# A change to a kernel

A Trainium2 kernel in raw Bass. Each change is traced through the code before it is run; then its result is given, and at the end why.

## The inputs

The reference program's inputs, by name, type and shape:

~~~text
x: float32 [1250, 128]
src: int32 [20000]
dst: int32 [20000]
edge_attr_50: float32 [20000, 50]
edge_weight: float32 [20000]
L0_gnn_f_w0: float32 [50, 128]
L0_gnn_f_b0: float32 [128]
L0_gnn_f_w1: float32 [128, 128]
L0_gnn_f_b1: float32 [128]
L0_gnn_f_w2: float32 [128, 128]
L0_gnn_f_b2: float32 [128]
L0_gnn_f_w3: float32 [128, 128]
L0_gnn_f_b3: float32 [128]
L0_gnn_lin1_w: float32 [128, 128]
L0_gnn_lin2_w: float32 [128, 128]
L0_gnn_lin2_b: float32 [128]
L0_gnn_lin_w: float32 [128, 128]
L0_gnn_lin_b: float32 [128]
~~~

## The kernel

This version passes the check below. Parts that the changes do not touch are left out, as marked.

~~~python
from contextlib import ExitStack
import concourse.bass as bass
from concourse import mybir
NODES, EDGES, FEAT, EDGE_FEAT = 1250, 20000, 128, 50
CUTOFF = 10.0
PI = 3.141592653589793
LN_EPS = 1e-5
TILE = 125
TILES = EDGES // TILE
TILES_PER_GROUP = 4
GROUP = TILE * TILES_PER_GROUP
GROUPS = EDGES // GROUP
PAIRS = GROUPS // 2
PAIR_TILES = 2 * TILES_PER_GROUP
ROWS = 128
NODE_CHUNKS = -(-NODES // ROWS)
NODES_PAD = NODE_CHUNKS * ROWS
FULL_CHUNKS = NODES // ROWS
REST = NODES - FULL_CHUNKS * ROWS
WINDOW = 64
MAX_PASSES = -(-NODES // WINDOW)
LAST_WINDOW = 2 * WINDOW
AGG_COLS = NODES + LAST_WINDOW
ODD_BASE = 64
RAW_GROUPS = 2
LN_STEPS = 8
GATHER_SLOTS = 8
TURN_PAIRS = 4
TURNS = PAIRS // TURN_PAIRS
LAST_TURN = TURNS - 1
LOAD_TURNS = PAIRS // 2
PICK_TILE = TILES_PER_GROUP - 1
FIRST_PICK = 3
PICKS = PAIRS - 1 - FIRST_PICK
def gathers_of(g):
    return TILES_PER_GROUP - (g % 2 and FIRST_PICK <= g // 2 < PAIRS - 1)
def uses_through(k):
    return k // TURN_PAIRS + (k % TURN_PAIRS > 0)
def gnn_layer(nc, lin1_xT, x_nodes, srcT, edge_tables, picked_src, dst_groups, edge_attrT, w_mlp, w_node, biases, row_b3, out):
    fp32 = mybir.dt.float32
    int32 = mybir.dt.int32
    bf16 = mybir.dt.bfloat16
    fp16 = mybir.dt.float16
    ALU = mybir.AluOpType
    ACT = mybir.ActivationFunctionType
    AX_X = mybir.AxisListType.X
    GELU = ACT.Gelu_apprx_tanh
    with ExitStack() as ctx:
        def sb(name, shape, dt=fp32):
            return ctx.enter_context(nc.sbuf_tensor(name, shape, dt))
        def sem(name):
            return ctx.enter_context(nc.semaphore(name))
        lin1_xT_sb = sb("lin1_xT_sb", [FEAT, FEAT + NODES_PAD])
        w_mlp_sb = sb("w_mlp_sb", [FEAT, 4, FEAT])
        w_node_sb = sb("w_node_sb", [FEAT, 2, FEAT])
        biases_sb = sb("biases_sb", [FEAT, 5])
        row_b3_sb = sb("row_b3_sb", [TILE, FEAT])
        xT_biased = sb("xT_biased", [FEAT, NODES_PAD])
        x_redo = sb("x_redo", [FEAT, LAST_WINDOW])
        xf_sb = sb("xf_sb", [ROWS, NODE_CHUNKS, FEAT])
        xf_dram = nc.dram_tensor("xf_dram", [NODES, FEAT], fp32, kind="Internal").ap()
# ... lines 62 to 74 left out
        lo_hi = sb("lo_hi", [GROUPS, 2])
        ident = sb("ident", [ROWS, ROWS])
        ones = sb("ones", [GROUPS, ROWS])
        diag = sb("diag", [GROUPS, 2, GROUPS])
        iota_i = sb("iota_i", [ROWS, MAX_PASSES * WINDOW], int32)
        iota_f = sb("iota_f", [ROWS, MAX_PASSES * WINDOW])
        lo_row = sb("lo_row", [1, GROUPS])
        last_lo = sb("last_lo", [ROWS, 1])
# ... lines 83 to 104 left out
        messages = sb("messages", [TILE, 4, TILES_PER_GROUP, FEAT])
        hit = sb("hit", [TILE, PAIR_TILES, WINDOW])
        onehot = sb("onehot", [TILE, 2, PAIR_TILES, WINDOW])
        hit_last = sb("hit_last", [TILE, PAIR_TILES, LAST_WINDOW])
        onehot_last = sb("onehot_last", [TILE, PAIR_TILES, LAST_WINDOW])
        aggT = sb("aggT", [FEAT, AGG_COLS])
        picked_i = sb("picked_i", [1, PICKS * TILE], int32)
# ... lines 112 to 117 left out
        nodeT = sb("nodeT", [FEAT, NODES_PAD])
        redoT = sb("redoT", [FEAT, LAST_WINDOW])
        stats = sb("stats", [ROWS, NODE_CHUNKS + 1, 6])
        mean_var = sb("mean_var", [ROWS, NODE_CHUNKS + 1, 2])
# ... lines 122 to 125 left out
        normed = sb("normed", [ROWS, NODE_CHUNKS, FEAT])
        normed_redo = sb("normed_redo", [LAST_WINDOW, FEAT])
        def bank(name):
            return ctx.enter_context(nc.psum_tensor(name, [128, 512], fp32))
# ... lines 130 to 139 left out
        out_bank = (ps23[1], ps_pick, ps1[0][:, 2 * FEAT:4 * FEAT])
        redo_bank = ps1[1][:, 0:LAST_WINDOW]
        out_redo = ps23[0][0:LAST_WINDOW, 0:FEAT]
        columns_bank = ps_agg[0:TILE, LAST_WINDOW:LAST_WINDOW + WINDOW]
        cut_from = LAST_WINDOW + WINDOW
        cut_bank = ps_agg[0:TILE, cut_from:cut_from + TILES]
        last_columns = ps_agg[0:TILE, cut_from + TILES:cut_from + TILES + LAST_WINDOW]
        def out_rows_of(c):
            k = c // 4
            return out_bank[k][:, (c - 4 * k) * FEAT:(c - 4 * k + 1) * FEAT]
# ... lines 150 to 197 left out
        last_base_ready = sem("last_base_ready")
        hit_done = sem("hit_done")
        message_done = sem("message_done")
        group_begun = sem("group_begun")
        scatter_done = sem("scatter_done")
# ... lines 203 to 214 left out
        node_gelu_done = sem("node_gelu_done")
        node3_done = sem("node3_done")
        ln_step = sem("ln_step")
        var_done = sem("var_done")
# ... lines 219 to 227 left out
        def _(sp):
            def load_edges(pair, slot):
                for b in range(2):
                    sp.dma_start(edge_in[b * ODD_BASE:b * ODD_BASE + EDGE_FEAT, slot, :],
                                 edge_attrT[bass.ds(pair, 1), b, :, :].rearrange("o f e -> (o f) e"))\
                        .then_inc(edge_loaded[slot], 16)
            sp.dma_start(src_idx[:, :], srcT).then_inc(src_loaded, 16)
            sp.dma_start(lin1_xT_sb[:, 0:x_split], lin1_xT[:, 0:x_split]).then_inc(x_first_loaded, 16)
            sp.dma_start(lin1_xT_sb[:, x_split:FEAT + NODES], lin1_xT[:, x_split:FEAT + NODES])\
                .then_inc(x_second_loaded, 16)
            sp.dma_start(tables[:, :, :], edge_tables).then_inc(tables_loaded, 16)
            load_edges(0, 0)
            load_edges(1, 1)
            xf_rows = xf_dram[0:FULL_CHUNKS * ROWS, :].rearrange("(c p) f -> p c f", p=ROWS)
            for k, (c0, c1) in enumerate(chunk_cuts):
                sp.wait_ge(xf_copied, k + 1)
                full = min(c1, FULL_CHUNKS)
                sp.dma_start(xf_rows[:, c0:full, :], xf_sb[:, c0:full, :]).then_inc(xf_stored, 16)
            sp.dma_start(xf_dram[FULL_CHUNKS * ROWS:NODES, :], xf_sb[0:REST, FULL_CHUNKS, :]).then_inc(xf_stored, 16)
            sp.wait_ge(passes_ready, 1)
            passes = sp.value_load(passes_i[0:1, 0:1], min_val=1, max_val=MAX_PASSES)
            sp.wait_ge(last_base_ready, 1)
            out_rows = out[0:FULL_CHUNKS * ROWS, :].rearrange("(c p) f -> p c f", p=ROWS)
            with sp.Fori(0, passes) as r:
                redo_row = sp.value_load(redo_col[0:1, bass.ds(r, 1)], min_val=0, max_val=NODES - LAST_WINDOW)
                with sp.Fori(0, LOAD_TURNS) as j:
                    next_even = sp.snap((j * 2 + 2) % PAIRS)
                    next_odd = sp.snap((j * 2 + 3) % PAIRS)
                    sp.wait_ge(l1_done, r * GROUPS + j * 4 + 2)
                    load_edges(next_even, 0)
                    sp.wait_ge(l1_done, r * GROUPS + j * 4 + 4)
                    load_edges(next_odd, 1)
                for k, (c0, c1) in enumerate(pieces):
                    sp.wait_ge(normed_done[k], r + 1)
                    full = min(c1, FULL_CHUNKS)
                    sp.dma_start(out_rows[:, c0:full, :], normed[:, c0:full, :]).then_inc(out_stored, 16)
                sp.dma_start(out[FULL_CHUNKS * ROWS:NODES, :], normed[0:REST, FULL_CHUNKS, :]).then_inc(out_stored, 16)
                sp.wait_ge(redo_normed, r + 1)
                sp.wait_ge(out_stored, r * 80 + 64)
                sp.sem_inc(pass_closed, 1)
                sp.dma_start(out[bass.ds(redo_row, LAST_WINDOW), :], normed_redo[:, :]).then_inc(out_stored, 16)
            for q in range(2):
                sp.wait_ge(edge_loaded[q], passes * (32 * LOAD_TURNS) + 32)
                sp.sem_inc(loads_drained, 1)
            sp.wait_ge(out_stored, passes * 80)
            sp.sem_inc(loads_drained, 1)
        @block.gpsimd
        def _(pool):
            nc.gpsimd.iota(iota_i[:, :], pattern=[[1, MAX_PASSES * WINDOW]], base=0, channel_multiplier=0)\
                .then_inc(consts_ready, 1)
            nc.gpsimd.memset(ones[:, :], 1.0).then_inc(consts_ready, 1)
            nc.gpsimd.memset(ident[:, :], 0.0).then_inc(consts_ready, 1)
            nc.gpsimd.iota(node_ids_i[:, :], pattern=[[ROWS, NODE_CHUNKS]], base=0, channel_multiplier=1)\
                .then_inc(consts_ready, 1)
            pool.wait_ge(consts_ready, 4)
            nc.gpsimd.affine_select(out=ident[:, :], in_=ident[:, :], compare_op=ALU.not_equal, fill=1.0,
                                    base=0, pattern=[[-1, ROWS]], channel_multiplier=1).then_inc(consts_ready, 1)
            pool.wait_ge(src_loaded, 16)
            for g in range(RAW_GROUPS):
                for t in range(TILES_PER_GROUP):
                    tile = g * TILES_PER_GROUP + t
                    nc.gpsimd.indirect_dma_start(
                        out=raw_x[:, g, t, :], out_offset=None, in_=x_nodes[:, :],
                        in_offset=bass.IndirectOffsetOnAxis(ap=src_idx[:, tile:tile + 1], axis=0),
                    ).then_inc(raw_landed[g], 16)
            pool.wait_ge(passes_ready, 1)
            passes = pool.value_load(passes_i[0:1, 0:1], min_val=1, max_val=MAX_PASSES)
            pool.wait_ge(xf_stored, 64)
            with pool.Fori(0, passes) as r:
                for g in range(RAW_GROUPS, GROUPS):
                    b = g % GATHER_SLOTS
                    ahead = g - (GATHER_SLOTS - 1) - (GATHER_SLOTS if g // 2 == TURN_PAIRS else 0)
                    pool.wait_ge(message_done, r * GROUPS + (message_credit + ahead))
                    pool.sem_inc(group_begun, 1)
                    for t in range(gathers_of(g)):
                        tile = g * TILES_PER_GROUP + t
                        nc.gpsimd.indirect_dma_start(
                            out=gathered[0:TILE, b, t, :], out_offset=None, in_=xf_dram[:, :],
                            in_offset=bass.IndirectOffsetOnAxis(ap=src_idx[0:TILE, tile:tile + 1], axis=0),
                        ).then_inc(gather_landed[b] if g < GROUPS - 1 else last_landed[t], 16)
        @block.scalar
        def _(act):
# ... lines 310 to 315 left out
            nc.scalar.activation(cosine[:, :], clamped[:, :], ACT.Sin, bias=half_pi[:, 0:1],
                                 scale=-PI / CUTOFF).then_inc(cosine_ready, 1)
            for k, (c0, c1) in enumerate(chunk_cuts):
                act.wait_ge(xf_product, k + 1)
                nc.scalar.activation(xf_sb[:, c0:c1, :], xf_bank[k][:, 0:(c1 - c0) * FEAT]
                                     .rearrange("p (c f) -> p c f", f=FEAT), ACT.Copy).then_inc(xf_copied, 1)
            nc.scalar.activation(act_scratch[:, 0:1], half_pi[:, 0:1], GELU)
            act.dma_start(w_node_sb[:, :, :], w_node).then_inc(late_loaded, 16)
            def gelu(out_ap, in_ap, layer, done):
                if layer is None:
                    nc.scalar.activation(out_ap, in_ap, GELU).then_inc(done, 1)
                else:
                    nc.scalar.activation(out_ap, in_ap, GELU, bias=biases_sb[:, layer:layer + 1]).then_inc(done, 1)
            act.wait_ge(w_loaded, 48)
            def gelu1(before, p, b):
                act.wait_ge(l1_done, before * (2 * TURN_PAIRS) + (2 * p + b + 1))
                gelu(h1[:, b, :], ps1[b][:, 0:GROUP], 0, act1_done)
            def gelu2(before, p, b):
                act.wait_ge(l2_done, before * (2 * TURN_PAIRS) + (2 * p + b + 1))
                gelu(h2[:, b, :], ps23[b][:, 0:GROUP], 1, act2_done)
            def gelu3(before, p, b):
                act.wait_ge(l3_done, before * (2 * TURN_PAIRS) + (2 * p + b + 1))
                gelu(h3[:, b, :], ps23[b][:, 0:GROUP], 2, act3_done)
            def gelu4(before, p, b):
                act.wait_ge(bias4_done, before * (2 * TURN_PAIRS) + (2 * p + b + bias4_credit + 1))
                slot = (2 * p + b) % 4
                gelu(h4[:, slot, :, :], pre4[:, slot, :, :], None, act4_done)
            def copy_raw(r, g):
                act.wait_ge(raw_turned, r * RAW_GROUPS + g + 1)
                nc.scalar.activation(raw_xT[:, g, :], ps_raw[g][:, :], ACT.Copy).then_inc(raw_copied, 1)
# ... lines 346 to 350 left out
            with act.Fori(0, passes) as r:
# ... lines 352 to 358 left out
                def pair(before, p):
                    gelu4(before, p - 1, 0)
                    gelu2(before, p, 0)
                    gelu2(before, p, 1)
                    gelu4(before, p - 1, 1)
                    gelu1(before, p + 1, 0)
                    gelu1(before, p + 1, 1)
                    if p == 1:
                        copy_raw(r, 0)
                        copy_raw(r, 1)
                    elif p == 3:
                        nc.scalar.activation(xT_biased[:, :], xT_sb, ACT.Identity, bias=biases_sb[:, 4:5])\
                            .then_inc(x_biased, 1)
                        act.wait_ge(last_base_ready, 1)
                        redo = act.value_load(redo_col[0:1, bass.ds(r, 1)], min_val=0, max_val=NODES - LAST_WINDOW)
                        nc.scalar.activation(x_redo[:, :], lin1_xT_sb[:, bass.ds(redo + FEAT, LAST_WINDOW)], ACT.Identity,
                                             bias=biases_sb[:, 4:5]).then_inc(x_biased, 1)
                    gelu3(before, p, 0)
                    gelu3(before, p, 1)
                for p in range(1, 2 * TURN_PAIRS):
                    pair(first, p)
                with act.Fori(1, LAST_TURN) as j:
                    for p in (4, 5, 6, 7):
                        pair(r * TURNS + j, p)
                last = r * TURNS + LAST_TURN
                gelu4(last, 3, 0)
                gelu4(last, 3, 1)
                def node_gelu(k):
                    n0, n1 = pieces[k][0] * ROWS, pieces[k][1] * ROWS
                    act.wait_ge(node2_done, r * 4 + (k + 1))
                    gelu(nodeT[:, n0:n1], node_bank[k][:, 0:n1 - n0], 3, node_gelu_done)
                def root(k, c0, c1):
                    act.wait_ge(var_done, r * 4 + (k + 1))
                    nc.scalar.activation(std[:, c0:c1].rearrange("p (c o) -> p c o", o=1), mean_var[:, c0:c1, 1:2],
                                         ACT.Sqrt, bias=eps[:, 0:1]).then_inc(std_done, 1)
                node_gelu(0)
# ... lines 395 to 405 left out
                act.wait_ge(node2_done, r * 4 + 4)
                gelu(redoT[:, :], redo_bank, 3, node_gelu_done)
                nc.scalar.activation(act_scratch[:, 1:2], half_pi[:, 0:1], ACT.Sqrt)
                root(3, NODE_CHUNKS, NODE_CHUNKS + 1)
                act.sem_inc(pass_closed, 1)
        @block.tensor
        def _(pe):
            pe.wait_ge(pad_zeroed, 1)
            for k, (c0, c1) in enumerate(chunk_cuts):
                if k == 0:
                    pe.wait_ge(x_first_loaded, 16)
                if k == 1:
                    pe.wait_ge(x_second_loaded, 16)
                for c in range(c0, c1):
                    last = nc.tensor.matmul(xf_bank[k][:, (c - c0) * FEAT:(c - c0 + 1) * FEAT],
                                            xT_sb[:, c * ROWS:(c + 1) * ROWS], lin1_sb, start=True, stop=True)
                last.then_inc(xf_product, 1)
            pe.wait_ge(consts_ready, 5)
            pe.wait_ge(diag_ready, 2)
            nc.tensor.matmul(ps_agg[:, 0:2 * GROUPS], ones[0:GROUPS, :],
                             diag[:, :, :].rearrange("p a g -> p (a g)"), start=True, stop=True).then_inc(rows_ready, 1)
            pe.wait_ge(w_loaded, 48)
            def layer1(loads, slot):
                pe.wait_ge(edge_loaded[slot], loads)
                for b in range(2):
                    rows = slice(b * ODD_BASE, b * ODD_BASE + EDGE_FEAT)
                    nc.tensor.matmul(ps1[b][:, 0:GROUP], w0[b], edge_in[rows, slot, :],
                                     start=True, stop=True).then_inc(l1_done, 1)
            layer1(32, 0)
            pe.wait_ge(passes_ready, 1)
            passes = pe.value_load(passes_i[0:1, 0:1], min_val=1, max_val=MAX_PASSES)
            with pe.Fori(0, passes) as r:
                def layer2(before, p, b):
                    pe.wait_ge(act1_done, before * (2 * TURN_PAIRS) + (2 * p + b + 1))
                    nc.tensor.matmul(ps23[b][:, 0:GROUP], w_mlp_sb[:, 1, :], h1[:, b, :],
                                     start=True, stop=True).then_inc(l2_done, 1)
                def layer3(before, p, b):
                    pe.wait_ge(act2_done, before * (2 * TURN_PAIRS) + (2 * p + b + 1))
                    nc.tensor.matmul(ps23[b][:, 0:GROUP], w_mlp_sb[:, 2, :], h2[:, b, :],
                                     start=True, stop=True).then_inc(l3_done, 1)
                def layer4(before, p, b):
                    g = before * (2 * TURN_PAIRS) + (2 * p + b)
                    pe.wait_ge(act3_done, g + 1)
                    pe.wait_ge(bias4_done, g + (bias4_credit - 1))
                    for t in range(TILES_PER_GROUP):
                        last = nc.tensor.matmul(ps4[b][0:TILE, t * FEAT:(t + 1) * FEAT],
                                                h3[:, b, t * TILE:(t + 1) * TILE], w_mlp_sb[:, 3, :],
                                                start=True, stop=True)
                    last.then_inc(l4_done, 1)
                def next_layer1(before, p):
                    layer1(before * (16 * TURN_PAIRS) + 32 * ((p + 1) // 2 + 1), (p + 1) % 2)
                def scatter_last(t):
                    b, tile = t // TILES_PER_GROUP, t % TILES_PER_GROUP
                    if t == 0:
                        pe.wait_ge(message_done, r * GROUPS + (GROUPS - 1 + message_credit))
                    elif b == 1 and tile < TILES_PER_GROUP - 1:
                        pe.wait_ge(last_message, r * (TILES_PER_GROUP - 1) + tile + 1)
                    elif b == 1:
                        pe.wait_ge(message_done, r * GROUPS + (GROUPS + message_credit))
                    ins = nc.tensor.matmul(ps_agg[:, 0:LAST_WINDOW], messages[:, 2 + b, tile, :], onehot_last[:, t, :],
                                           start=(t == 0), stop=(t == PAIR_TILES - 1))
                    if t == PAIR_TILES - 1:
                        ins.then_inc(scatter_done, 2)
                def scatter(before, p, b):
                    g, slot = before * (2 * TURN_PAIRS) + (2 * p + b), (2 * p + b) % 4
                    pe.wait_ge(message_done, g + (message_credit + 1))
                    pe.wait_ge(agg_added, before * (2 * TURN_PAIRS) + (2 * p + agg_credit))
                    for t in range(TILES_PER_GROUP):
                        last = nc.tensor.matmul(ps_agg[:, b * WINDOW:(b + 1) * WINDOW], messages[:, slot, t, :],
                                                onehot[:, p % 2, b * TILES_PER_GROUP + t, :],
                                                start=(t == 0), stop=(t == TILES_PER_GROUP - 1))
                    last.then_inc(scatter_done, 1)
                def turn_raw(g):
                    pe.wait_ge(raw_landed[g], 16 * TILES_PER_GROUP)
                    pe.wait_ge(agg_added, r * GROUPS + agg_credit)
                    pe.wait_ge(message_done, r * GROUPS + message_credit)
                    for t in range(TILES_PER_GROUP):
                        last = nc.tensor.matmul(ps_raw[g][:, t * ROWS:(t + 1) * ROWS], raw_x[:, g, t, :], ident[:, :],
                                                start=True, stop=True)
                    last.then_inc(raw_turned, 1)
                def lin1_raw(g):
                    pe.wait_ge(raw_copied, r * RAW_GROUPS + g + 1)
                    for t in range(TILES_PER_GROUP):
                        last = nc.tensor.matmul(ps_raw[g][:, t * FEAT:(t + 1) * FEAT],
                                                raw_xT[:, g, t * ROWS:(t + 1) * ROWS], lin1_sb, start=True, stop=True)
                    last.then_inc(raw_product, 1)
                def spread_pick_row(before, turn, p):
                    pe.wait_ge(picked_cast, r + 1)
                    pe.wait_ge(message_done, before * (2 * TURN_PAIRS) + (2 * p + message_credit))
                    nc.tensor.matmul(ps_pick[:, 3 * FEAT:3 * FEAT + TILE], ones_row[:, :],
                                     picked_f[0:1, bass.ds(turn * (TURN_PAIRS * TILE) + (p - FIRST_PICK) * TILE, TILE)],
                                     start=True, stop=True).then_inc(pick_row_done, 1)
                def pick_rows(turn, p):
                    pe.wait_ge(pick_ready, r * PICKS + turn * TURN_PAIRS + (p - FIRST_PICK + 1))
                    for c in range(NODE_CHUNKS):
                        last = nc.tensor.matmul(ps_pick[0:TILE, 0:3 * FEAT], pick[:, c, :],
                                                xf_parts[:, c, :, :].rearrange("p a f -> p (a f)"),
                                                start=(c == 0), stop=(c == NODE_CHUNKS - 1))
                    last.then_inc(pick_done, 1)
                def add_residual(k):
                    c0, c1 = pieces[k]
                    for c in range(c0, c1):
                        nc.tensor.matmul(out_rows_of(c), xT_biased[:, c * ROWS:(c + 1) * ROWS], ident[:, :],
                                         start=(c == c0), stop=False)
                def pair(before, turn, p, prologue):
                    if p == 1:
                        pe.wait_ge(parts_ready, 1)
                    layer4(before, p - 1, 0)
                    layer2(before, p, 0)
                    layer4(before, p - 1, 1)
                    layer2(before, p, 1)
                    next_layer1(before, p)
                    if p == 1:
                        turn_raw(0)
                        turn_raw(1)
                    elif p == 2:
                        lin1_raw(0)
                        lin1_raw(1)
                    elif p - 2 >= FIRST_PICK or not prologue:
                        pick_rows(turn, p - 2)
                    layer3(before, p, 0)
                    if p >= 2:
                        scatter(before, p - 2, 0)
                    layer3(before, p, 1)
                    if p - 1 >= FIRST_PICK or not prologue:
                        spread_pick_row(before, turn, p - 1)
                    if p >= 2:
                        scatter(before, p - 2, 1)
                pe.wait_ge(pass_closed, r * 3 + close_credit)
                first = r * TURNS
                layer2(first, 0, 0)
                layer2(first, 0, 1)
                next_layer1(first, 0)
                layer3(first, 0, 0)
                layer3(first, 0, 1)
                for p in range(1, 2 * TURN_PAIRS):
                    pair(first, 0, p, True)
                with pe.Fori(1, LAST_TURN) as j:
                    for p in (4, 5, 6, 7):
                        pair(r * TURNS + j, j, p, False)
                last = r * TURNS + LAST_TURN
                pick_rows(LAST_TURN, 2)
                layer4(last, 3, 0)
                pe.wait_ge(late_loaded, 16)
                pe.wait_ge(x_biased, r * 2 + 2)
                pe.wait_ge(last_base_ready, 1)
                redo = pe.value_load(redo_col[0:1, bass.ds(r, 1)], min_val=0, max_val=NODES - LAST_WINDOW)
                pe.wait_ge(act3_done, r * GROUPS + GROUPS)
                add_residual(0)
                scatter(last, 2, 0)
                layer4(last, 3, 1)
                scatter(last, 2, 1)
                add_residual(1)
                pe.wait_ge(agg_added, r * GROUPS + (GROUPS - 2 + agg_credit))
                pe.wait_ge(act1_done, r * GROUPS + (GROUPS + 2))
                def lin2(k):
                    n0, n1 = pieces[k][0] * ROWS, pieces[k][1] * ROWS
                    nc.tensor.matmul(node_bank[k][:, 0:n1 - n0], w_node_sb[:, 0, :], aggT[:, n0:n1],
                                     start=True, stop=True).then_inc(node2_done, 1)
                def lin(k):
                    c0, c1 = pieces[k]
                    pe.wait_ge(node_gelu_done, r * 4 + (k + 1))
                    if k == 2:
                        add_residual(2)
                    for c in range(c0, c1):
                        last = nc.tensor.matmul(out_rows_of(c), nodeT[:, c * ROWS:(c + 1) * ROWS], w_node_sb[:, 1, :],
                                                start=False, stop=(c == c1 - 1))
                    last.then_inc(node3_done, 1)
                lin2(0)
                lin2(1)
                lin2(2)
                lin(0)
                lin(1)
                lin(2)
                for t in range(TILES_PER_GROUP):
                    scatter_last(t)
                nc.tensor.matmul(out_redo, x_redo[:, :], ident[:, :], start=True, stop=False)
                for t in range(TILES_PER_GROUP, PAIR_TILES):
                    scatter_last(t)
                pe.wait_ge(agg_added, r * GROUPS + (GROUPS + agg_credit))
                nc.tensor.matmul(redo_bank, w_node_sb[:, 0, :], aggT[:, bass.ds(redo, LAST_WINDOW)],
                                 start=True, stop=True).then_inc(node2_done, 1)
                pe.wait_ge(node_gelu_done, r * 4 + 4)
                nc.tensor.matmul(out_redo, redoT[:, :], w_node_sb[:, 1, :], start=False, stop=True).then_inc(node3_done, 1)
        @block.vector
        def _(dve):
            steps = [0]
            def chain(ins):
                steps[0] += 1
                ins.then_inc(setup_step, 1)
                dve.wait_ge(setup_step, steps[0])
            nc.vector.memset(xT_sb[:, NODES:NODES_PAD], 0.0).then_inc(pad_zeroed, 1)
            nc.vector.memset(half_pi[:, :], PI / 2).then_inc(clamped_ready, 1)
            nc.vector.memset(eps[:, :], LN_EPS).then_inc(pass_closed, close_credit)
            nc.vector.memset(h4[:, 0, 0, :], 0.0).then_inc(message_done, message_credit)
            nc.vector.memset(h4[:, 1, 0, :], 0.0).then_inc(bias4_done, bias4_credit)
            chain(nc.vector.memset(aggT[:, :], 0.0))
            dve.wait_ge(groups_loaded, 16)
            chain(nc.vector.tensor_copy(dstg_f[:, :], dstg_i[:, :]))
            nc.vector.tensor_reduce(lo_hi[:, 0:1], dstg_f[:, :], axis=AX_X, op=ALU.min)
            chain(nc.vector.tensor_reduce(lo_hi[:, 1:2], dstg_f[:, :], axis=AX_X, op=ALU.max))
            dve.wait_ge(consts_ready, 5)
            nc.vector.tensor_scalar(diag[:, 0, :], ident[0:GROUPS, 0:GROUPS], lo_hi[:, 0:1], None, ALU.mult).then_inc(diag_ready, 1)
            nc.vector.tensor_scalar(diag[:, 1, :], ident[0:GROUPS, 0:GROUPS], lo_hi[:, 1:2], None, ALU.mult).then_inc(diag_ready, 1)
            dist = tables[0:TILE, 1, :].bitcast(fp32)
            dve.wait_ge(tables_loaded, 16)
            nc.vector.tensor_scalar(clamped[:, :], dist, 0.0, CUTOFF, ALU.max, ALU.min).then_inc(clamped_ready, 1)
            nc.vector.tensor_copy(iota_f[:, :], iota_i[:, :])
            nc.vector.tensor_copy(dst_f[:, :], tables[0:TILE, 0, :])
            nc.vector.tensor_scalar(not_above[:, :], dist, CUTOFF, None, ALU.is_le)
            chain(nc.vector.tensor_scalar(inside[:, :], dist, 0.0, 0.5, ALU.is_ge, ALU.mult))
            nc.vector.tensor_copy(node_ids[:, :], node_ids_i[:, :])
            dve.wait_ge(rows_ready, 1)
            starts = iota_f[0:1, :].rearrange("p (w n) -> p w n", n=WINDOW)[:, :, 0:1]
            nc.vector.tensor_copy(lo_row[:, :], ps_agg[0:1, 0:GROUPS])
            nc.vector.tensor_reduce(last_lo[:, :], ps_agg[:, GROUPS - 2:GROUPS], axis=AX_X, op=ALU.min)
# ... lines 622 to 625 left out
            chain(nc.vector.tensor_scalar(spans[:, GROUPS - 2:GROUPS], last_span[:, :].to_broadcast((1, 2)),
                                          float(WINDOW) / LAST_WINDOW, None, ALU.mult))
            chain(nc.vector.tensor_reduce(max_span[:, :], spans[:, :], axis=AX_X, op=ALU.max))
            chain(nc.vector.tensor_scalar(pass_needed[:, :], starts.rearrange("p w o -> p (w o)"), max_span[:, 0:1],
# ... lines 630 to 632 left out
            dve.wait_ge(xf_copied, 3)
            xf_whole = [xf_bank[k][:, 0:(c1 - c0) * FEAT].rearrange("p (c f) -> p c f", f=FEAT)
                        for k, (c0, c1) in enumerate(chunk_cuts)]
            parts = [[xf_parts[:, c0:c1, part, :] for c0, c1 in chunk_cuts] for part in range(3)]
            for k in range(3):
                last = nc.vector.tensor_copy(parts[0][k], xf_whole[k])
# ... lines 639 to 653 left out
                                    None, ALU.min)
            chain(nc.vector.tensor_scalar(last_base_raw[:, :], starts.rearrange("p w o -> p (w o)"),
                                          float(LAST_WINDOW) / WINDOW, last_lo[0:1, 0:1], ALU.mult, ALU.add))
            nc.vector.tensor_scalar(last_col[:, :], last_base_raw[:, :], float(NODES), None, ALU.min)
            nc.vector.tensor_scalar(redo_col[:, :], last_base_raw[:, :], float(NODES - LAST_WINDOW), None, ALU.min)\
                .then_inc(last_base_ready, 1)
            first_last = TILES - PAIR_TILES
            nc.vector.tensor_scalar(dst_rel[:, first_last:TILES], dst_f[:, first_last:TILES], last_lo[0:TILE, 0:1], None,
                                    ALU.subtract)
            chain(nc.vector.tensor_tensor(
                dst_rel[:, 0:first_last].rearrange("p (g t) -> p g t", t=TILES_PER_GROUP),
                dst_f[:, 0:first_last].rearrange("p (g t) -> p g t", t=TILES_PER_GROUP),
                ps_agg[0:TILE, 0:GROUPS - 2].rearrange("p (g o) -> p g o", o=1)
                .to_broadcast((TILE, GROUPS - 2, TILES_PER_GROUP)), ALU.subtract))
            nc.vector.tensor_tensor(inside[:, :], inside[:, :], not_above[:, :], ALU.mult).then_inc(agg_added, agg_credit)
            dve.wait_ge(cosine_ready, 1)
            chain(nc.vector.tensor_scalar(half_cos[:, :], cosine[:, :], 1.0, None, ALU.add))
            chain(nc.vector.tensor_tensor(cut[:, :], half_cos[:, :], inside[:, :], ALU.mult))
            dve.wait_ge(passes_ready, 1)
            passes = dve.value_load(passes_i[0:1, 0:1], min_val=1, max_val=MAX_PASSES)
            dve.wait_ge(w_loaded, 48)
            with dve.Fori(0, passes) as r:
                nodes = iota_f[0:TILE, bass.ds(r * WINDOW, WINDOW)]
                columns = columns_bank.rearrange("p (o n) -> p o n", o=1).to_broadcast((TILE, PAIR_TILES, WINDOW))
                def add_bias4(before, p, b):
                    dve.wait_ge(l4_done, before * (2 * TURN_PAIRS) + (2 * p + b + 1))
                    nc.vector.tensor_tensor(
                        pre4[:, (2 * p + b) % 4, :, :], ps4[b][0:TILE, :].rearrange("p (t f) -> p t f", f=FEAT),
                        row_b3_sb[:, :].rearrange("p (o f) -> p o f", o=1).to_broadcast((TILE, TILES_PER_GROUP, FEAT)),
                        ALU.add).then_inc(bias4_done, 1)
                def weigh_onehot(before, turn, p):
                    tiles = bass.ds(turn * (TURN_PAIRS * PAIR_TILES) + p * PAIR_TILES, PAIR_TILES)
                    dst = dst_rel[:, tiles].rearrange("p (t o) -> p t o", o=1).to_broadcast((TILE, PAIR_TILES, WINDOW))
                    factor = cut_bank[:, tiles].rearrange("p (t o) -> p t o", o=1).to_broadcast((TILE, PAIR_TILES, WINDOW))
                    nc.vector.tensor_tensor(hit[:, :, :], dst, columns, ALU.is_equal).then_inc(hit_done, 1)
                    dve.wait_ge(hit_done, before * TURN_PAIRS + (p + 1))
                    return nc.vector.tensor_tensor(onehot[:, p % 2, :, :], hit[:, :, :], factor, ALU.mult)
                def message(before, p, b, rows_of_x):
                    dve.wait_ge(act4_done, before * (2 * TURN_PAIRS) + (2 * p + b + 1))
                    slot = (2 * p + b) % 4
                    return nc.vector.tensor_tensor(messages[:, slot, :, :], h4[:, slot, :, :], rows_of_x, ALU.mult)
                def message_raw(g):
                    dve.wait_ge(raw_product, r * RAW_GROUPS + g + 1)
                    return message(first, 0, g, ps_raw[g][0:TILE, :].rearrange("p (t f) -> p t f", f=FEAT))
                def columns_to_psum():
                    dve.wait_ge(raw_used, r + 1)
                    dve.sem_inc(copies_begun, 1)
                    nc.vector.tensor_copy(columns_bank, nodes).then_inc(columns_copied, 1)
                    nc.vector.tensor_copy(cut_bank, cut[:, :]).then_inc(columns_copied, 1)
                    pass_start = iota_f[0:TILE, bass.ds(r * WINDOW, 1)]
                    nc.vector.tensor_scalar(last_columns, iota_f[0:TILE, 0:LAST_WINDOW], pass_start, pass_start,
                                            ALU.add, ALU.add).then_inc(columns_copied, 1)
                    dve.wait_ge(columns_copied, r * 3 + 3)
                last_tiles = slice(TILES - PAIR_TILES, TILES)
                last_shape = (TILE, PAIR_TILES, LAST_WINDOW)
                def hit_last_pair():
                    nc.vector.tensor_tensor(
                        hit_last[:, :, :], dst_rel[:, last_tiles].rearrange("p (t o) -> p t o", o=1).to_broadcast(last_shape),
                        last_columns.rearrange("p (o n) -> p o n", o=1).to_broadcast(last_shape), ALU.is_equal)\
                        .then_inc(hit_last_done, 1)
                def weigh_last_pair():
                    dve.wait_ge(hit_last_done, r + 1)
                    nc.vector.tensor_tensor(
                        onehot_last[:, :, :], hit_last[:, :, :],
                        cut_bank[:, last_tiles].rearrange("p (t o) -> p t o", o=1).to_broadcast(last_shape), ALU.mult)
                def landed(slot, turn, p, per_use, per_pass, extra):
                    dve.wait_ge(gather_landed[slot],
                                r * (per_use * per_pass + extra) + turn * per_use + (per_use * uses_through(p) + extra))
                def message_even(before, turn, p):
                    slot = 2 * p % GATHER_SLOTS
                    landed(slot, turn, p, 64, TURNS - (p % TURN_PAIRS == 0), 0)
                    message(before, p, 0, gathered[0:TILE, slot, :, :]).then_inc(message_done, 1)
                def sum_pick(turn, p, slot):
                    number = r * PICKS + turn * TURN_PAIRS + (p - FIRST_PICK + 1)
                    dve.wait_ge(pick_done, number)
                    nc.vector.tensor_reduce(
                        gathered[0:TILE, slot, PICK_TILE, :].rearrange("p (f o) -> p f o", o=1),
                        ps_pick[0:TILE, 0:3 * FEAT].rearrange("p (a f) -> p f a", f=FEAT),
                        axis=AX_X, op=ALU.add).then_inc(pick_summed, 1)
                    dve.wait_ge(pick_summed, number)
                def message_odd(before, turn, p, picked):
                    slot = (2 * p + 1) % GATHER_SLOTS
                    if picked:
                        sum_pick(turn, p, slot)
                    landed(slot, turn, p, 48, TURNS - (p % TURN_PAIRS in (0, TURN_PAIRS - 1)),
                           16 if 0 < p % TURN_PAIRS < FIRST_PICK else 0)
                    message(before, p, 1, gathered[0:TILE, slot, :, :]).then_inc(message_done, 1)
                def message_last(before, t):
                    if t == 0:
                        dve.wait_ge(act4_done, before * (2 * TURN_PAIRS) + 2 * TURN_PAIRS)
                    dve.wait_ge(last_landed[t], r * 16 + 16)
                    ins = nc.vector.tensor_tensor(messages[:, 3, t, :], h4[:, 3, t, :],
                                                  gathered[0:TILE, GATHER_SLOTS - 1, t, :], ALU.mult)
                    if t < TILES_PER_GROUP - 1:
                        ins.then_inc(last_message, 1)
                    else:
                        ins.then_inc(message_done, 1)
                def build_pick(turn, p):
                    dve.wait_ge(pick_row_done, r * PICKS + turn * TURN_PAIRS + (p - FIRST_PICK + 1))
                    row = ps_pick[:, 3 * FEAT:3 * FEAT + TILE].rearrange("p (o e) -> p o e", o=1)\
                        .to_broadcast((ROWS, NODE_CHUNKS, TILE))
                    ids = node_ids[:, :].rearrange("p (c o) -> p c o", o=1).to_broadcast((ROWS, NODE_CHUNKS, TILE))
                    nc.vector.tensor_tensor(pick[:, :, :], row, ids, ALU.is_equal).then_inc(pick_ready, 1)
                def add_windows(before, p):
                    cols = [dve.value_load(base_col[0:1, bass.ds(before * (2 * TURN_PAIRS) + (2 * p + b), 1)], min_val=0, max_val=NODES)
                            for b in range(2)]
                    for b in range(2):
                        dve.wait_ge(scatter_done, before * (2 * TURN_PAIRS) + (2 * p + 2))
                        dve.wait_ge(agg_added, before * (2 * TURN_PAIRS) + (agg_credit + 2 * p + b))
                        window = aggT[:, bass.ds(cols[b], WINDOW)]
                        nc.vector.tensor_tensor(window, window, ps_agg[:, b * WINDOW:(b + 1) * WINDOW], ALU.add).then_inc(agg_added, 1)
                def pair(before, turn, p, prologue):
                    add_bias4(before, p - 1, 0)
                    add_bias4(before, p - 1, 1)
                    if p == 2:
                        message_raw(0).then_inc(raw_used, 1)
                        columns_to_psum()
                        weigh_onehot(before, turn, 0).then_inc(message_done, 1)
                        message_raw(1).then_inc(message_done, 1)
                    else:
                        weigh_onehot(before, turn, p - 2)
                        if prologue and p == 4:
                            hit_last_pair()
                        elif prologue and p == 5:
                            weigh_last_pair()
                        message_even(before, turn, p - 2)
                        message_odd(before, turn, p - 2, p - 2 >= FIRST_PICK or not prologue)
                    if p - 1 >= FIRST_PICK or not prologue:
                        build_pick(turn, p - 1)
                    add_windows(before, p - 2)
                first = r * TURNS
                add_bias4(first, 0, 0)
                add_bias4(first, 0, 1)
                dve.wait_ge(picked_loaded, 16)
                nc.vector.memset(ones_row[:, :], 1.0)
                nc.vector.tensor_copy(picked_f[:, :], picked_i[:, :]).then_inc(picked_cast, 1)
                for p in range(2, 2 * TURN_PAIRS):
                    pair(first, 0, p, True)
                with dve.Fori(1, LAST_TURN) as j:
                    for p in (4, 5, 6, 7):
                        pair(r * TURNS + j, j, p, False)
                last = r * TURNS + LAST_TURN
                weigh_onehot(last, LAST_TURN, 2)
                message_even(last, LAST_TURN, 2)
                add_bias4(last, 3, 0)
                message_odd(last, LAST_TURN, 2, True)
                add_bias4(last, 3, 1)
                add_windows(last, 2)
                col = dve.value_load(last_col[0:1, bass.ds(r, 1)], min_val=0, max_val=NODES)
                ln = [0]
                def ln_chain(ins):
                    ln[0] += 1
                    ins.then_inc(ln_step, 1)
                    dve.wait_ge(ln_step, r * LN_STEPS + ln[0])
                def variance(k, c0, c1):
                    dve.wait_ge(node3_done, r * 4 + (k + 1))
                    for c in range(c0, c1):
                        ins = nc.vector.bn_stats(stats[:, c, :], out_redo if c == NODE_CHUNKS else out_rows_of(c))
                    ln_chain(ins)
                    dve.sem_inc(stats_seen, 1)
                    for c in range(c0, c1):
                        ins = nc.vector.bn_aggr(mean_var[:, c, :], stats[:, c, :])
                    ins.then_inc(var_done, 1)
                def invert(k, c0, c1):
                    dve.wait_ge(std_done, r * 4 + (k + 1))
                    ln_chain(nc.vector.reciprocal(rstd[:, c0:c1], std[:, c0:c1]))
                def negate_mean(c0, c1):
                    nc.vector.scalar_tensor_tensor(
                        shift[:, c0:c1].rearrange("p (c o) -> p c o", o=1), mean_var[:, c0:c1, 0:1], -1.0,
                        rstd[:, c0:c1].rearrange("p (c o) -> p c o", o=1), ALU.mult, ALU.mult).then_inc(shift_done, 1)
                def normalise(c):
                    return nc.vector.tensor_scalar(normed[:, c, :], out_rows_of(c),
                                                   mean_var[:, c, 0:1], rstd[:, c:c + 1], ALU.subtract, ALU.mult)
                message_even(last, LAST_TURN, 3)
                variance(0, *pieces[0])
                message_last(last, 0)
# ... lines 830 to 841 left out
                dve.wait_ge(agg_added, r * GROUPS + (GROUPS - 2 + agg_credit))
                window = aggT[:, bass.ds(col, LAST_WINDOW)]
                nc.vector.tensor_tensor(window, window, ps_agg[:, 0:LAST_WINDOW], ALU.add).then_inc(agg_added, 2)
                normalise(6)
                normalise(7).then_inc(normed_done[1], 1)
# ... lines 847 to 849 left out
                invert(3, NODE_CHUNKS, NODE_CHUNKS + 1)
                nc.vector.tensor_scalar(normed_redo[:, :], out_redo, mean_var[:, NODE_CHUNKS, 0:1],
                                        rstd[:, NODE_CHUNKS:NODE_CHUNKS + 1], ALU.subtract, ALU.mult)\
                    .then_inc(redo_normed, 1)
                dve.sem_inc(pass_closed, 1)
                assert ln[0] == LN_STEPS
_INS = ["lin1_xT", "x_nodes", "srcT", "edge_tables", "picked_src", "dst_groups", "edge_attrT", "w_mlp", "w_node", "biases",
        "row_b3"]
def kernel(**inputs):
# ... lines 859 to 863 left out
    def per_edge(a):
        return np.pad(a.reshape(TILES, TILE).T, ((0, ROWS - TILE), (0, 0)))
# ... lines 866 to 868 left out
    data = {
        "lin1_xT": np.concatenate([w["lin1_w"], get["x"].T], axis=1), "x_nodes": get["x"],
        "srcT": per_edge(get["src"]),
        "edge_tables": np.stack([per_edge(get["dst"]), per_edge(get["edge_weight"]).view(np.int32)], axis=1),
        "picked_src": get["src"].reshape(PAIRS, PAIR_TILES, TILE)[FIRST_PICK:PAIRS - 1, PAIR_TILES - 1].reshape(1, PICKS * TILE),
        "dst_groups": get["dst"].reshape(GROUPS, GROUP),
        "edge_attrT": get["edge_attr_50"].reshape(PAIRS, 2, GROUP, EDGE_FEAT).transpose(0, 1, 3, 2),
        "w_mlp": np.stack([w0, w["f_w1"], w["f_w2"], w["f_w3"]], axis=1),
        "w_node": np.stack([w["lin2_w"], w["lin_w"]], axis=1),
        "biases": np.stack([w["f_b0"], w["f_b1"], w["f_b2"], w["lin2_b"], w["lin_b"]], axis=1),
        "row_b3": w["f_b3"].reshape(1, FEAT),
    }
    nc = bacc.Bacc("TRN2", target_bir_lowering=False, num_devices=1)
    arrays, args = {}, []
    for name in _INS:
        a = np.ascontiguousarray(data[name])
        arrays[f"in_{name}"] = a
        args.append(nc.dram_tensor(f"in_{name}", a.shape, mybir.dt.from_np(a.dtype), kind="ExternalInput").ap())
    args.append(nc.dram_tensor("out_0", (NODES, FEAT), mybir.dt.float32, kind="ExternalOutput").ap())
# ... lines 888 to 891 left out
~~~

## The check

Each version is built for the chip and then run in the instruction-level simulator with its race detector on. The run must end, and the outputs must be finite and agree with the reference within bounds. A version can fail by a data race, a semaphore race, a deadlock, NaN or inf, wrong values, a read of memory that it has not written, or a refusal by the build. The simulator fills memory that was never written with NaN and refuses most reads of bytes that still belong to an earlier tile.

## Change 1, to the kernel above

~~~diff
--- before.py
+++ after.py
@@ -681,12 +681,12 @@
                         pre4[:, (2 * p + b) % 4, :, :], ps4[b][0:TILE, :].rearrange("p (t f) -> p t f", f=FEAT),
                         row_b3_sb[:, :].rearrange("p (o f) -> p o f", o=1).to_broadcast((TILE, TILES_PER_GROUP, FEAT)),
                         ALU.add).then_inc(bias4_done, 1)
-                def weigh_onehot(before, turn, p):
+                def weigh_onehot(turn, p):
                     tiles = bass.ds(turn * (TURN_PAIRS * PAIR_TILES) + p * PAIR_TILES, PAIR_TILES)
                     dst = dst_rel[:, tiles].rearrange("p (t o) -> p t o", o=1).to_broadcast((TILE, PAIR_TILES, WINDOW))
                     factor = cut_bank[:, tiles].rearrange("p (t o) -> p t o", o=1).to_broadcast((TILE, PAIR_TILES, WINDOW))
                     nc.vector.tensor_tensor(hit[:, :, :], dst, columns, ALU.is_equal).then_inc(hit_done, 1)
-                    dve.wait_ge(hit_done, before * TURN_PAIRS + (p + 1))
+                    dve.wait_ge(hit_done, r * (PAIRS - 1) + turn * TURN_PAIRS + (p + 1))
                     return nc.vector.tensor_tensor(onehot[:, p % 2, :, :], hit[:, :, :], factor, ALU.mult)
                 def message(before, p, b, rows_of_x):
                     dve.wait_ge(act4_done, before * (2 * TURN_PAIRS) + (2 * p + b + 1))
@@ -768,10 +768,10 @@
                     if p == 2:
                         message_raw(0).then_inc(raw_used, 1)
                         columns_to_psum()
-                        weigh_onehot(before, turn, 0).then_inc(message_done, 1)
+                        weigh_onehot(turn, 0).then_inc(message_done, 1)
                         message_raw(1).then_inc(message_done, 1)
                     else:
-                        weigh_onehot(before, turn, p - 2)
+                        weigh_onehot(turn, p - 2)
                         if prologue and p == 4:
                             hit_last_pair()
                         elif prologue and p == 5:
@@ -793,7 +793,7 @@
                     for p in (4, 5, 6, 7):
                         pair(r * TURNS + j, j, p, False)
                 last = r * TURNS + LAST_TURN
-                weigh_onehot(last, LAST_TURN, 2)
+                weigh_onehot(LAST_TURN, 2)
                 message_even(last, LAST_TURN, 2)
                 add_bias4(last, 3, 0)
                 message_odd(last, LAST_TURN, 2, True)
~~~

### Trace

1. Hunk by hunk.
   - Hunk 1: `weigh_onehot` loses its parameter `before`. Its wait on `hit_done` changes from `before * TURN_PAIRS + (p + 1)` to `r * (PAIRS - 1) + turn * TURN_PAIRS + (p + 1)`. It touches semaphore `hit_done`, which orders the write of `hit` before its read. The access patterns of `hit`, `onehot`, `dst_rel`, `columns` and `cut_bank` are unchanged.
   - Hunk 2: two calls inside vector `pair`, for `p == 2` and for the rest, drop the first argument.
   - Hunk 3: the call after the inner loop becomes `weigh_onehot(LAST_TURN, 2)`.

2. Constants. GROUP = 125 * 4 = 500, GROUPS = 40, PAIRS = 20, TURN_PAIRS = 4, TURNS = 5, LAST_TURN = 4. The new factor PAIRS - 1 is therefore 19.

3. How many increments does `hit_done` get in one pass? The only printed increment is `nc.vector.tensor_tensor(hit[:, :, :], dst, columns, ALU.is_equal).then_inc(hit_done, 1)`, one per call.
   - Prologue: `for p in range(2, 2 * TURN_PAIRS)` calls for pairs 0, 1, 2, 3, 4, 5, which is 6.
   - Inner loop: `dve.Fori(1, LAST_TURN)` gives j = 1, 2, 3 with p - 2 = 2, 3, 4, 5, which is 12.
   - Tail: `weigh_onehot(LAST_TURN, 2)`, 1.
   The sum is 19. Pair 19 goes through `hit_last_pair`, which signals `hit_last_done` instead. The factor 19 matches the printed increments.

4. Values at r = 0.
   - First call: turn 0, p 0, waits for 1, and the count is 1.
   - Last prologue call: p 5 waits for 6, count 6.
   - j = 1, p 2: 4 + 3 = 7, count 7.
   - j = 2, p 5: 8 + 6 = 14. The count is 6 + 4 + 4 = 14.
   - j = 3, p 5: 12 + 6 = 18, count 18.
   - Tail: 16 + 3 = 19, count 19.
   Each wait names exactly the increment just issued, so it neither passes early nor starves.

5. Values at r = 1. The first call waits for 19 + 0 + 1 = 20, and the count is 19 + 1 = 20. The tail waits for 19 + 19 = 38, with 38 issued. At r = 2 the first wait is 39 and the count 39.

6. The old expression was (r * 5 + turn) * 4 + p + 1, so r = 1 began at 21 with 20 increments printed. That would starve on a second pass. The earlier version passes, so either the check's data needs only one pass, or some unseen line adds to `hit_done`. The deciding lines may be partly left out: kernel. At r = 0 the two expressions are equal, so one pass behaves the same either way. With more passes and only the printed increments, the new value is the exact one.

7. Is the `hit` to `onehot` read-after-write still closed? The Trainium skill's Vector engine page warns that the drain between two Vector instructions does not make a same-engine read-after-write safe and that a semaphore does. The wait for the exact count of step 4 stands between the two, and only the Vector queue increments `hit_done` in the printed lines. One increment therefore meets each wait.

8. Could the next `hit` write overtake the earlier `onehot` read? The pair of instructions and everything between successive calls are unchanged. In the prologue, pair 0's `onehot` multiply signals `message_done`, and `message_raw(1)` follows it on the same in-order queue. No wait was removed, only its number rewritten, and at r = 0 the number is the same.

9. Are all callers converted? The printed calls are the `p == 2` branch, the else branch and the tail, and all three pass two arguments. `return nc.vector.tensor_tensor(onehot...)` still returns the instruction, so `.then_inc(message_done, 1)` has something to attach to. A leftover use of `before` inside the function? `tiles` uses `turn`, and `dst`, `factor` and the wait do not name `before`. No NameError arises.

10. Is the expression legal in a wait? `r` is the outer loop variable, and the function is defined inside `with dve.Fori(0, passes) as r:`. `turn` is 0 or 4 as a Python number, or the loop value `j`. The same form is already used by `build_pick`: `r * PICKS + turn * TURN_PAIRS + (p - FIRST_PICK + 1)`. Multiplying by a number that is not a power of two occurs in `r * TURNS + j`. No new buffer, operand or PSUM access exists, so there is no space to add up.

11. Weighing. Nothing printed points at a race, a starved wait or a build refusal. The riskiest place is the read of `hit` by the `onehot` multiply, closed by `dve.wait_ge(hit_done, r * (PAIRS - 1) + turn * TURN_PAIRS + (p + 1))`, whose value equals the running count. The remaining doubt is an unseen increment of `hit_done` combined with several passes. The forecast is a pass.

Verdict before the run: it passes the check (chance of passing: 96 in 100).

### Result

The version passed the check.

## Why change 1 passed

A near version deadlocked:

~~~text
DeadlockException: Deadlock detected!
simulate(): machine quiescent with 11 timeline(s) still parked — deadlock:
  Core 0: DVE waits for an instruction of its own.
  The program has branches, so an instruction said to be still to come may never run.
  Core 0: DVE is stuck at I-2169 (TensorTensor, kernel.py:690): hit_done (Sem145) is 20 and must be >= 21. DVE I-2163 (TensorTensor, kernel.py:688) adds 1 on each pass of its loop, and DVE is stuck in that loop at I-2169; 10 more instructions would add to it.
[cut]
~~~

From that version to this one (the hunks that bear on the fault; 4 others are left out):

~~~diff
--- before.py
+++ after.py
@@ -18,7 +18,7 @@
 FULL_CHUNKS = NODES // ROWS
 REST = NODES - FULL_CHUNKS * ROWS
-WINDOW = 32
+WINDOW = 64
 MAX_PASSES = -(-NODES // WINDOW)
-LAST_WINDOW = 4 * WINDOW
+LAST_WINDOW = 2 * WINDOW
 AGG_COLS = NODES + LAST_WINDOW
 ODD_BASE = 64
@@ -682,10 +682,10 @@
                         row_b3_sb[:, :].rearrange("p (o f) -> p o f", o=1).to_broadcast((TILE, TILES_PER_GROUP, FEAT)),
                         ALU.add).then_inc(bias4_done, 1)
-                def weigh_onehot(before, turn, p):
+                def weigh_onehot(turn, p):
                     tiles = bass.ds(turn * (TURN_PAIRS * PAIR_TILES) + p * PAIR_TILES, PAIR_TILES)
                     dst = dst_rel[:, tiles].rearrange("p (t o) -> p t o", o=1).to_broadcast((TILE, PAIR_TILES, WINDOW))
                     factor = cut_bank[:, tiles].rearrange("p (t o) -> p t o", o=1).to_broadcast((TILE, PAIR_TILES, WINDOW))
                     nc.vector.tensor_tensor(hit[:, :, :], dst, columns, ALU.is_equal).then_inc(hit_done, 1)
-                    dve.wait_ge(hit_done, before * TURN_PAIRS + (p + 1))
+                    dve.wait_ge(hit_done, r * (PAIRS - 1) + turn * TURN_PAIRS + (p + 1))
                     return nc.vector.tensor_tensor(onehot[:, p % 2, :, :], hit[:, :, :], factor, ALU.mult)
                 def message(before, p, b, rows_of_x):
@@ -769,8 +769,8 @@
                         message_raw(0).then_inc(raw_used, 1)
                         columns_to_psum()
-                        weigh_onehot(before, turn, 0).then_inc(message_done, 1)
+                        weigh_onehot(turn, 0).then_inc(message_done, 1)
                         message_raw(1).then_inc(message_done, 1)
                     else:
-                        weigh_onehot(before, turn, p - 2)
+                        weigh_onehot(turn, p - 2)
                         if prologue and p == 4:
                             hit_last_pair()
@@ -794,5 +794,5 @@
                         pair(r * TURNS + j, j, p, False)
                 last = r * TURNS + LAST_TURN
-                weigh_onehot(last, LAST_TURN, 2)
+                weigh_onehot(LAST_TURN, 2)
                 message_even(last, LAST_TURN, 2)
                 add_bias4(last, 3, 0)
~~~

The place most likely to break is the self-wait between the write of `hit` and its read. A value above the increments issued so far parks Vector on its own later work. A value too low lets the read through early.

The code gives 6 + 12 + 1 = 19 calls a pass, because the last pair signals `hit_last_done` instead. `dve.wait_ge(hit_done, r * (PAIRS - 1) + turn * TURN_PAIRS + (p + 1))` counts 19 per pass, so it asks for 1 to 19 at r = 0 and for 20 first at r = 1.

The near version has the old `before * TURN_PAIRS + (p + 1)`, which counts 20 per pass. Its first wait at r = 1 is 5 * 4 + 0 + 1 = 21, with 19 + 1 = 20 issued. The message prints exactly that: `hit_done` "is 20 and must be >= 21", with Vector waiting for an instruction of its own.

Its `WINDOW = 32` likely brought the second pass. The kernel before the change kept the same expression and passed. With 20 shown as the true count, it can only have run one pass, where both expressions agree. At the same `WINDOW = 64` this version likely ran one pass too, so its r = 1 values are not run. The count rests on the code, confirmed by the message.

On a chip. No chip run of this version is shown, and a pass in the simulator leaves that open.

The trace in hindsight. The forecast was right. Steps 3 to 6 decided it: 19 increments a pass, equal waits at r = 0, and the old first wait of 21 against 20 at r = 1, which the near version's message repeats. Step 6 left open whether an unseen line adds to `hit_done`; the message closes that, since a hidden increment would have raised the count above 20. The other explanation in step 6, a single pass for the earlier version, therefore stands. The new expression on a second pass rests on the count, not on a run.

To carry over. When a wait target is computed from loop variables, count the increments of one whole pass, leaving out iterations that signal another semaphore, and check the first wait of the second pass, even if the test data runs only one.
